# A change to a kernel

A Trainium2 kernel in raw Bass. Each change is traced through the code before it is run; then its result is given, and at the end why.

## The inputs

The reference program's inputs, by name, type and shape:

~~~text
L0_attn_hidden_states: float32 [4, 512, 512]
L0_attn_wq: float32 [512, 512]
L0_attn_bq: float32 [512]
L0_attn_wk: float32 [512, 512]
L0_attn_bk: float32 [512]
L0_attn_wv: float32 [512, 512]
L0_attn_bv: float32 [512]
L0_attn_wl: float32 [512, 512]
L0_attn_bl: float32 [512]
L0_ffn_w1: float32 [1376, 512]
L0_ffn_w2: float32 [1376, 512]
L0_ffn_w3: float32 [512, 1376]
~~~

## The kernel

This version passes the check below. Parts that the changes do not touch are left out, as marked.

~~~python
from contextlib import ExitStack
import numpy as np
import concourse.bass as bass
from concourse import mybir
F32 = mybir.dt.float32
F32R = mybir.dt.float32r
BF16 = mybir.dt.bfloat16
ALU = mybir.AluOpType
ACT = mybir.ActivationFunctionType
AX = mybir.AxisListType
P = 128
NF4 = np.array([-1.0, -0.6961928009986877, -0.5250730514526367, -0.39491748809814453,
                -0.28444138169288635, -0.18477343022823334, -0.09105003625154495, 0.0,
                0.07958029955625534, 0.16093020141124725, 0.24611230194568634,
                0.33791524171829224, 0.44070982933044434, 0.5626170039176941,
                0.7229568362236023, 1.0], dtype=np.float32)
BOUNDS = (NF4[:-1] + NF4[1:]) * np.float32(0.5)
LEVELS = len(BOUNDS)
QBLOCK = 64
EPS = 1e-5
TINY = 1.2e-38
STEEP = float(2.0 ** 64)
def level_bound(i):
    b = BOUNDS[i]
    return float(b if NF4[i + 1] > 0 else np.nextafter(b, np.float32(2.0), dtype=np.float32))
def layer_kernel(nc, x, wq, bq, wk, bk, wv, bv, w1, w2, w3, out):
    B, S, E = x.shape
    T = B * S
    KC = E // P
    H, D = 32, 16
    HID = w1.shape[0]
    NJ = -(-HID // P)
    HLAST = HID - (NJ - 1) * P
    TB = 256
    NB = T // TB
    NT = TB // P
    Q4 = 4
    TI = TB // Q4
    GI = 16
    NG = TI // GI
    Q_TERMS = [0, 0, 0, 1, 1, 2]
    K_TERMS = [0, 1, 2, 0, 1, 0]
    KS = D * len(Q_TERMS)
    JA = 5
    J_OF = [range(JA), range(JA, NJ)]
    BLOCKS_A = JA * P * E // (P * QBLOCK)
    BLOCKS_B = (HID - JA * P) * E // (P * QBLOCK)
    BLOCKS_3 = HID * E // (P * QBLOCK)
    NA, N_B, N3 = (-(-b // NB) for b in (BLOCKS_A, BLOCKS_B, BLOCKS_3))
    NJH = max(len(js) for js in J_OF)
    QN = 2 * NA + N3
    FA, FB = NA * QBLOCK, N_B * QBLOCK
    LATE = 2
    FIRST_B = (5, 4, 6)
    N_CONST = 5
    NY, NYF, NYB = 3, 2, 3
    xf = x.rearrange("b s e -> (b s) e")
    of = out.rearrange("b s e -> (b s) e")
    flat = [w.rearrange("a b -> (a b)") for w in (w1, w2, w3)]
    qk_d = nc.dram_tensor("qk_parts", [2, 3, E, T], BF16, kind="Internal").ap()
    v_d = nc.dram_tensor("v_feature_major", [E, T], F32, kind="Internal").ap()
    xT_d = nc.dram_tensor("x_feature_major", [E, T], F32, kind="Internal").ap()
    ctx_d = nc.dram_tensor("context_feature_major", [E, T], F32, kind="Internal").ap()
    x1_d = nc.dram_tensor("x1_feature_major", [E, T], F32, kind="Internal").ap()
    dq_d = nc.dram_tensor("dequantised", [3, HID * E], F32, kind="Internal").ap()
    def features(t, t0, n=TB):
        return t.rearrange("(c p) t -> p c t", p=P)[:, :, bass.ds(t0, n)]
    with ExitStack() as both, ExitStack() as first:
        def sb(name, shape, dt, stack=first):
            return stack.enter_context(nc.sbuf_tensor(name, shape, dt))
        def sem(name):
            return both.enter_context(nc.semaphore(name))
        def bank(name, n):
            return both.enter_context(nc.psum_tensor(name, [P, n, 512], F32))
        ident = sb("ident", [P, P], F32, both)
        ident_r = sb("ident_r", [P, P], F32R, both)
        unit = sb("unit", [P, QN], F32, both)
        half_neg = sb("half_neg", [P, NT], F32, both)
        bound_b = sb("bound_b", [P, LEVELS], F32, both)
        part = sb("part", [P, T // P, E], F32, both)
        def in_part(lo, hi):
            return part[:, lo:hi].rearrange("p a e -> p (a e)")
        ctx = in_part(0, 4)[0:Q4 * D].rearrange("p (h i) -> p h i", h=H)
        y1 = in_part(4, 6).rearrange("p (c t) -> p c t", c=KC)
        ctxT = in_part(6, 8).rearrange("p (c t) -> p c t", c=KC)
        diag1 = in_part(8, 9)[:, 0:NT * P].rearrange("p (k m) -> p k m", k=NT)
        mean1 = in_part(8, 9)[:, NT * P:NT * P + TB]
        ve1 = in_part(9, 10)[:, 0:NT]
        rstd1 = in_part(9, 10)[:, NT:2 * NT]
        ones = in_part(9, 10)[:, P:2 * P]
        mean_w = in_part(9, 10)[:, 2 * P:3 * P]
        vT = in_part(10, 12).rearrange("p (c t) -> p c t", c=KC)
        x_tok = part[:, 12:14]
        xT = in_part(14, 16).rearrange("p (c t) -> p c t", c=KC)
        first_b = in_part(10, 16)
        fb_w, fb_acc = first_b[:, 0:2 * FB], first_b[:, 2 * FB:4 * FB]
        fb_y = first_b[:, 4 * FB:(4 + 2 * NYF) * FB].rearrange("p (y f) -> p y f", y=NYF)
        w_h = sb("w_h", [P, 3, KC, E], F32R)
        w_l = sb("w_l", [P, 3, KC, E], F32R)
        bias = sb("bias", [P, 3, KC], F32)
        x_h = sb("x_h", [P, KC, TB], F32R)
        x_l = sb("x_l", [P, KC, TB], F32R)
        qk = sb("qk", [P, 2, KC, TB], F32)
        qk_part = sb("qk_part", [P, 2, 3, KC * TB], BF16)
        q_st = sb("q_st", [KS, H, TB], BF16)
        k_st = sb("k_st", [KS, H, TB], BF16)
        v_bd = sb("v_bd", [P, Q4, D, TI], F32)
        prob2 = sb("prob2", [P, 2, TI, H], F32)
        prob, probT = prob2[:, 0], prob2[:, 1]
        smax = sb("smax", [P, TI], F32)
        ssum = sb("ssum", [P, TI], F32)
        srec = sb("srec", [P, TI], F32)
        sq1 = ctxT
        nf_raw = sb("nf_raw", [P, QN * QBLOCK], F32)
        nf_w = sb("nf_w", [P, QN * QBLOCK], F32)
        nf_acc = sb("nf_acc", [P, QN * QBLOCK], F32)
        nf_y = sb("nf_y", [P, NY, QN * QBLOCK], F32)
        nf_max = sb("nf_max", [P, QN], F32)
        nf_den = sb("nf_den", [P, QN], F32)
        nf_rec = sb("nf_rec", [P, QN], F32)
        nf_scale = sb("nf_scale", [P, QN], F32)
        wst = prob2[:].rearrange("p a i h -> p a (i h)").rearrange("p a (m e) -> p a m e", e=E)
        first.close()
        f1_h = sb("f1_h", [P, 2, KC, NJ * P], F32R, both)
        f1_l = sb("f1_l", [P, 2, KC, NJ * P], F32R, both)
        f3_h = sb("f3_h", [P, NJ, E], F32R, both)
        f3_l = sb("f3_l", [P, NJ, E], F32R, both)
        NS = 5
        stg = sb("stg", [P, NS + 1, KC, P], F32, both)
        x1 = sb("x1", [P, KC, TB], F32, both)
        x1_h = sb("x1_h", [P, KC, TB], F32R, both)
        x1_l = sb("x1_l", [P, KC, TB], F32R, both)
        silu = sb("silu", [P, 2, TB], F32, both)
        hid = silu
        hid_h = sb("hid_h", [P, NJH, TB], F32R, both)
        hid_l = sb("hid_l", [P, NJH, TB], F32R, both)
        nb_w = sb("nb_w", [P, 2 * FB], F32, both)
        rest = stg[:].rearrange("p s c k -> p (s c k)")
        nb_y = rest[:, 0:NYB * 2 * FB].rearrange("p (y f) -> p y f", y=NYB)
        nb_acc = rest[:, NYB * 2 * FB:(NYB + 1) * 2 * FB]
        o_tok = rest[:, 0:NT * E].rearrange("p (k e) -> p k e", k=NT)
        nb_max = sb("nb_max", [P, 2 * N_B], F32, both)
        nb_den = sb("nb_den", [P, 2 * N_B], F32, both)
        nb_scale = sb("nb_scale", [P, 2 * N_B], F32, both)
        nb_rec = sb("nb_rec", [P, 2 * N_B], F32, both)
        st6 = sb("st6", [P, 2, 6], F32, both)
        mv = sb("mv", [P, 2, 2], F32, both)
        ve2 = sb("ve2", [P, 2], F32, both)
        rstd2 = sb("rstd2", [P, 2], F32, both)
        nmr2 = sb("nmr2", [P, 2], F32, both)
        ps_t = bank("ps_t", 2)
        ps_a = bank("ps_a", 2)
        ps_s = bank("ps_s", 2)
        ps_c = bank("ps_c", 2)
        s_const = sem("s_const")
        s_identr = sem("s_identr")
        s_bias = sem("s_bias")
        s_wload = [sem(f"s_wload{i}") for i in range(3)]
        s_wtr = sem("s_wtr")
        s_wh = sem("s_wh")
        s_wl = sem("s_wl")
        s_x = sem("s_x")
        s_xtr = sem("s_xtr")
        s_xT = sem("s_xT")
        s_xh = sem("s_xh")
        s_xl = sem("s_xl")
        s_proj = sem("s_proj")
        s_evac = sem("s_evac")
        s_part_h = sem("s_part_h")
        s_part_r = sem("s_part_r")
        s_part_m = sem("s_part_m")
        s_part_l = sem("s_part_l")
        s_st_q = sem("s_st_q")
        s_st_k = sem("s_st_k")
        s_st_v = sem("s_st_v")
        s_st_xT = sem("s_st_xT")
        s_ld_stack = sem("s_ld_stack")
        s_ld_v = sem("s_ld_v")
        s_score = sem("s_score")
        s_smax = sem("s_smax")
        s_ssub = sem("s_ssub")
        s_exp = sem("s_exp")
        s_ssum = sem("s_ssum")
        s_srec = sem("s_srec")
        s_norm = sem("s_norm")
        s_probT = sem("s_probT")
        s_pv = sem("s_pv")
        s_ctx = sem("s_ctx")
        s_st_ctx = sem("s_st_ctx")
        s_ld_ln = sem("s_ld_ln")
        s_y = sem("s_y")
        s_mean = sem("s_mean")
        s_mean_sb = sem("s_mean_sb")
        s_cen = sem("s_cen")
        s_sq = sem("s_sq")
        s_var = sem("s_var")
        s_ve = sem("s_ve")
        s_rstd = sem("s_rstd")
        s_diag = sem("s_diag")
        s_spread = sem("s_spread")
        s_spread_sb = sem("s_spread_sb")
        s_x1 = sem("s_x1")
        s_st_x1 = sem("s_st_x1")
        s_nld = sem("s_nld")
        s_nmax = sem("s_nmax")
        s_nden = sem("s_nden")
        s_nrec = sem("s_nrec")
        s_nscale = sem("s_nscale")
        s_nnorm = sem("s_nnorm")
        s_ny = sem("s_ny")
        s_nacc = sem("s_nacc")
        s_ndq = sem("s_ndq")
        s_nst = sem("s_nst")
        s_bld = sem("s_bld")
        s_bmax = sem("s_bmax")
        s_bden = sem("s_bden")
        s_brec = sem("s_brec")
        s_bnorm = sem("s_bnorm")
        s_bscale = sem("s_bscale")
        s_by = sem("s_by")
        s_bacc = sem("s_bacc")
        s_bdq = sem("s_bdq")
        s_bst = sem("s_bst")
        s_stg = [sem(f"s_stg{i}") for i in range(NS + 1)]
        s_pad = sem("s_pad")
        s_ftr = sem("s_ftr")
        s_fh = sem("s_fh")
        s_fl = sem("s_fl")
        s_x1ld = sem("s_x1ld")
        s_x1h = sem("s_x1h")
        s_x1l = sem("s_x1l")
        s_gu = sem("s_gu")
        s_silu = sem("s_silu")
        s_hid = sem("s_hid")
        s_hh = sem("s_hh")
        s_hl = sem("s_hl")
        s_down = sem("s_down")
        s_part = sem("s_part")
        s_sum = sem("s_sum")
        s_bn = sem("s_bn")
        s_mv = sem("s_mv")
        s_ve2 = sem("s_ve2")
        s_rstd2 = sem("s_rstd2")
        s_nmr2 = sem("s_nmr2")
        s_o = sem("s_o")
        s_out = [sem(f"s_out{k}") for k in range(NT)]
        def wait(eng, s, value):
            if not (isinstance(value, int) and value <= 0):
                eng.wait_ge(s, value)
        def waits(eng, *pairs):
            for s, v in pairs:
                if not isinstance(v, int):
                    eng.compute_val(v)
            for s, v in pairs:
                wait(eng, s, v)
        def hold(eng, s, value):
            eng.wait_ge(s_const, N_CONST)
            wait(eng, s, value)
        def phase_1_over(eng):
            eng.wait_ge(s_st_x1, 16 * NB)
            eng.wait_ge(s_nst, 3 * 16 * NB)
        def attention_over(eng):
            eng.wait_ge(s_pv, NG * NB)
            eng.wait_ge(s_nst, 3 * 16 * NB)
        def first_block(n):
            return isinstance(n, int) and n == 0
        def iterations(eng, body, between=lambda: None):
            body(0, True, False, False)
            body(1, True, True, False)
            with eng.Fori(2, NB) as n:
                body(n, True, True, True)
            body(NB, False, True, True)
            body(NB + 1, False, False, True, between)
        def start_of(n, count, blocks):
            lap = count * NB - blocks
            return 0 if isinstance(n, int) and n == 0 else (n * count - lap) * QBLOCK
        def rows_view(t, lo, hi):
            return t[lo * E:hi * E].rearrange("(p f) -> p f", p=P)
        PARTS = [(rows_view(flat[w], 0, hi), rows_view(dq_d[w], 0, hi), blocks, count, col)
                 for w, hi, blocks, count, col in ((0, JA * P, BLOCKS_A, NA, 0), (1, JA * P, BLOCKS_A, NA, FA),
                                                   (2, HID, BLOCKS_3, N3, 2 * FA))]
        PARTS_B = [(rows_view(flat[w], JA * P, HID), rows_view(dq_d[w], JA * P, HID), w * FB) for w in range(2)]
        def blocks_of(t):
            return t.rearrange("p (b k) -> p b k", k=QBLOCK)
        def slice_buffers(n):
            return (fb_w, fb_acc, fb_y, NYF) if isinstance(n, int) and n == 0 else (nb_w[:], nb_acc, nb_y, NYB)
        def gu(j):
            return (ps_a, ps_s)[(j // 2) % 2][:, j % 2]
# ... lines 289 to 307 left out
        def prep_bank(i):
            return ps_s[:, i % 2] if i % 4 < 2 else ps_a[:, i % 2]
# ... lines 310 to 315 left out
            def token(v):
                if not isinstance(v, int):
                    for size in (1, 2, 4):
                        sp.compute_val(v * size)
                return v
            def places(n):
                at = [start_of(n, count, blocks) for _, _, blocks, count, _ in PARTS]
                for v in at:
                    if not isinstance(v, int):
                        sp.compute_val(v * 4)
                return at
            def load_x(n):
                t0 = token(n * TB)
                wait(sp, s_xtr, n)
                sp.dma_start(x_tok[:], xf[bass.ds(t0, TB), :].rearrange("(k p) e -> p k e", p=P)
                             ).then_inc(s_x, 16)
            def load_slice(n):
                at = places(n)
                wait(sp, s_nnorm, n)
                for w, (src, _, _, count, col) in enumerate(PARTS):
                    sp.dma_start(nf_raw[:, col:col + count * QBLOCK],
                                 src[:, bass.ds(at[w], count * QBLOCK)]).then_inc(s_nld, 16)
# ... lines 338 to 341 left out
                def token(v):
                    if not known:
                        for size in (1, 2, 4):
                            sp.compute_val(v * size)
                    return v
# ... lines 347 to 433 left out
            def known(n):
                return isinstance(n, int)
            def offset(v):
                if not known(v):
                    sp.compute_val(v * 4)
                return v
            def load_x1(half, n):
                t0 = offset(n * TB)
                wait(sp, s_x1l, NB * half + n)
                sp.dma_start(x1[:], features(x1_d, t0)).then_inc(s_x1ld, 16)
            def load_slice_b(n):
                at = offset(start_of(n, N_B, BLOCKS_B))
                if not (known(n) and n == 1):
                    wait(sp, s_by, LEVELS * n)
                for src, _, col in PARTS_B:
                    sp.dma_start(slice_buffers(n)[0][:, col:col + FB], src[:, bass.ds(at, FB)]).then_inc(s_bld, 16)
            def store_slice(n):
                at = offset(start_of(n, N_B, BLOCKS_B))
                wait(sp, s_bdq, n + 1)
                for _, dst, col in PARTS_B:
                    sp.dma_start(dst[:, bass.ds(at, FB)], slice_buffers(n)[1][:, col:col + FB]).then_inc(s_bst, 16)
            def store(n):
                for k in range(NT):
                    t0 = offset(n * TB + k * P)
                    wait(sp, s_o, NT * n + k + 1)
                    sp.dma_start(of[bass.ds(t0, P), :], o_tok[:, k]).then_inc(s_out[k], 16)
            def begin():
                attention_over(sp)
                load_slice_b(0)
                load_x1(0, 0)
                stage(2 * NS)
# ... lines 465 to 518 left out
                def rest(i):
                    v = qk[:, i].rearrange("p c t -> p (c t)")
                    pool.wait_ge(s_part_h, 2 * n + i + 1)
                    pool.tensor_tensor(v, v, qk_part[:, i, 0], ALU.subtract).then_inc(s_part_r, 1)
                def low(i):
                    pool.wait_ge(s_part_m, 2 * n + i + 1)
                    pool.tensor_tensor(qk_part[:, i, 2], qk[:, i].rearrange("p c t -> p (c t)"),
                                       qk_part[:, i, 1], ALU.subtract).then_inc(s_part_l, 1)
# ... lines 527 to 550 left out
            def keep_scale_b(n):
                pool.wait_ge(s_bmax, n + 1)
                wait(pool, s_bdq, n)
                pool.tensor_tensor(nb_scale[:], nb_max[:], unit[:, 0:2 * N_B], ALU.mult).then_inc(s_bscale, 1)
            def dequantise_b(n):
                pool.wait_ge(s_bscale, n + 1)
                pool.wait_ge(s_bacc, LEVELS * (n + 1))
                v = blocks_of(slice_buffers(n)[1])
                pool.tensor_tensor(v, v, nb_scale[:].unsqueeze(2).to_broadcast([P, 2 * N_B, QBLOCK]), ALU.mult
                                   ).then_inc(s_bdq, 1)
            def low(half, n):
                nj = len(J_OF[half])
                done = len(J_OF[0]) * NB * half + nj * n
                for j in range(nj):
                    pool.wait_ge(s_hh, done + j + 1)
                    if j == 0:
                        wait(pool, s_down, NT * (NB * half + n))
                    pool.tensor_tensor(hid_l[:, j], hid[:, j % 2], hid_h[:, j].bitcast(F32), ALU.subtract
                                       ).then_inc(s_hl, 1)
            def split(half, n):
                before = len(J_OF[0]) * NB * half + len(J_OF[half]) * (n + 1)
                pool.wait_ge(s_x1h, NB * half + n + 2)
                wait(pool, s_gu, before)
                pool.tensor_tensor(x1_l[:], x1[:], x1_h[:].bitcast(F32), ALU.subtract).then_inc(s_x1l, 1)
            def rstd(n):
                for k in range(NT):
                    pool.wait_ge(s_ve2, NT * n + k + 1)
                    pool.tensor_tensor(rstd2[:, k:k + 1], ve2[:, k:k + 1], half_neg[:, 0:1], ALU.pow
                                       ).then_inc(s_rstd2, 1)
            def begin():
                keep_scale_b(0)
                split(0, -1)
            iterations(pool, body, begin)
            dequantise_b(0)
            def ffn(half, n, last=False):
                if not half and not last:
                    keep_scale_b(n + 1)
                low(half, n)
                if not (half and last):
                    split(half, n)
                if not half and not last:
                    dequantise_b(n + 1)
                if half:
                    rstd(n)
# ... lines 595 to 603 left out
        def _(act):
            act.wait_ge(s_const, N_CONST + 1 + LEVELS)
            act.activation(ident_r[:], ident[:], ACT.Copy).then_inc(s_identr, 1)
            def cut_x(n):
                wait(act, s_st_xT, 16 * n)
                act.wait_ge(s_xtr, n + 1)
                act.activation(xT[:].rearrange("p c t -> p (c t)"), ps_t[:].rearrange("p a b -> p (a b)"),
                               ACT.Copy).then_inc(s_xT, 1)
                act.wait_ge(s_xT, n + 1)
                wait(act, s_proj, 6 * n)
                act.activation(x_h[:], xT[:], ACT.Copy).then_inc(s_xh, 1)
# ... lines 615 to 621 left out
                def steep(lo, hi, unit):
                    for i in range(lo, hi):
                        if i == 0:
                            act.wait_ge(s_nnorm, unit + 1)
                        at = LEVELS * unit + i
                        wait(act, s_nacc, at - NY + 1)
                        act.activation(nf_y[:, i % NY], nf_w[:], ACT.Identity,
                                       bias=bound_b[:, i:i + 1], scale=STEEP).then_inc(s_ny, 1)
                step = [0]
                def some(k):
                    hi = min(step[0] + k, LEVELS - LATE)
                    steep(step[0], hi, n)
                    step[0] = hi
                def exp(g):
                    if att:
                        act.wait_ge(s_ssub, NG * (n - 1) + g + 1)
                        act.activation(prob[:, g * GI:(g + 1) * GI], prob[:, g * GI:(g + 1) * GI], ACT.Exp,
                                       scale=1.0 / float(np.sqrt(np.float32(D)))).then_inc(s_exp, 1)
# ... lines 640 to 651 left out
                    def middle(i):
                        act.wait_ge(s_part_r, 2 * n + i + 1)
                        act.activation(qk_part[:, i, 1], qk[:, i].rearrange("p c t -> p (c t)"), ACT.Copy
                                       ).then_inc(s_part_m, 1)
# ... lines 656 to 685 left out
                def out_of_psum(ready, copied):
                    if ln:
                        act.wait_ge(ready, n - 1)
                        act.activation(mean1, ps_t[:, 0, 0:TB], ACT.Copy).then_inc(copied, 1)
# ... lines 690 to 711 left out
            def prepare(stages):
                lo = prep_at[0]
                prep_at[0] = hi = min(lo + stages, len(prep))
                for i in range(lo, hi):
                    w, j = prep[i]
                    act.wait_ge(s_ftr, i + 1)
                    src = prep_bank(i)
                    if w < 2:
                        dst, src = f1_h[:, w, :, j * P:(j + 1) * P], src.rearrange("p (c k) -> p c k", c=KC)
                    else:
                        dst = f3_h[:, j]
                    act.activation(dst, src, ACT.Copy).then_inc(s_fh, 1)
            step_b = [0]
            def steep_b(steps, n):
                w, _, y, ring = slice_buffers(n)
                for i in range(step_b[0], min(step_b[0] + steps, LEVELS)):
                    if i == 0:
                        act.wait_ge(s_bnorm, n + 1)
                    wait(act, s_bacc, LEVELS * n + i - ring + 1)
                    act.activation(y[:, i % ring], w, ACT.Identity,
                                   bias=bound_b[:, i:i + 1], scale=STEEP).then_inc(s_by, 1)
                step_b[0] = min(step_b[0] + steps, LEVELS)
            def split(block_n, done):
                act.wait_ge(s_x1ld, 16 * (block_n + 1))
                wait(act, s_gu, done)
                act.activation(x1_h[:], x1[:], ACT.Copy).then_inc(s_x1h, 1)
            def between():
                if prep_at[0] == 0:
                    prepare(3)
                    split(0, 0)
                    prepare(3 * JA - 3)
                    steep_b(FIRST_B[0] + NYF, 0)
                else:
                    steep_b(FIRST_B[1], 0)
            iterations(act, body, between)
            steep_b(LEVELS, 0)
# ... lines 748 to 751 left out
                def some(k):
                    if not half and not last:
                        steep_b(k, n + 1)
                def high(j):
                    act.wait_ge(s_hid, done + j + 1)
                    if j == 0:
                        wait(act, s_down, NT * block_n)
                    act.activation(hid_h[:, j], hid[:, j % 2], ACT.Copy).then_inc(s_hh, 1)
# ... lines 760 to 796 left out
            def turn_x(n):
                pe.wait_ge(s_x, 16 * (n + 1))
                wait(pe, s_xT, n)
                for c in range(KC):
                    for k in range(NT):
                        t = pe.transpose(ps_t[:].rearrange("p a b -> p (a b)")[:, c * TB + k * P:c * TB + k * P + P],
                                         x_tok[:, k, c * P:(c + 1) * P], ident[:])
                t.then_inc(s_xtr, 1)
# ... lines 805 to 817 left out
            def three(dst, wh, wl, rh, rl, start, stop, skip=False):
                pe.matmul(dst, wh, rh, start=start, stop=False, skip_group_check=skip)
                pe.matmul(dst, wh, rl, start=False, stop=False, skip_group_check=skip)
                return pe.matmul(dst, wl, rh, start=False, stop=stop, skip_group_check=skip)
            def body(n, proj, att, ln, between=lambda: None):
                def scores(g):
                    b = n - 1
                    if not att:
                        return
                    wait(pe, s_ssub, NG * b + g - 1)
                    for i in range(GI):
                        for q in range(Q4):
                            s = q * TI + g * GI + i
                            t = pe.matmul(ps_s[32 * q:32 * q + 32, g % 2, i * H:(i + 1) * H],
                                          q_st[:, :, s], k_st[:, :, s], start=True, stop=True)
                    t.then_inc(s_score, 1)
                def project(u):
                    if not proj:
                        return
                    i, half = divmod(u, 2)
                    wait(pe, s_evac, 6 * n + u - 1)
                    for a in range(2):
                        m = 2 * half + a
                        for c in range(KC):
                            t = three(ps_a[:, u % 2, a * TB:a * TB + TB],
                                      w_h[:, i, c, m * P:(m + 1) * P], w_l[:, i, c, m * P:(m + 1) * P],
                                      x_h[:, c], x_l[:, c], c == 0, c == KC - 1)
                    t.then_inc(s_proj, 1)
# ... lines 846 to 935 left out
                def down(k, js):
                    for j in js:
                        if k == 0:
                            pe.wait_ge(s_hh, done + j + 1)
                            pe.wait_ge(s_hl, done + j + 1)
                        tok, chunk = slice(k * P, (k + 1) * P), J_OF[half][j]
                        t = three(ps_c[:, k], hid_h[:, j, tok], hid_l[:, j, tok], f3_h[:, chunk], f3_l[:, chunk],
                                  half == 1 and j == 0, j == nj - 1, skip=not half)
                    return t
# ... lines 945 to 963 left out
        def _(dve):
            def scales(n):
                dve.wait_ge(s_nld, 3 * 16 * (n + 1))
                wait(dve, s_nscale, n)
                dve.tensor_reduce(nf_max[:], blocks_of(nf_raw[:]), AX.X, ALU.max, apply_absolute_value=True
                                  ).then_inc(s_nmax, 1)
                dve.wait_ge(s_nmax, n + 1)
                dve.tensor_scalar(nf_den[:], nf_max[:], TINY, None, ALU.max).then_inc(s_nden, 1)
                dve.wait_ge(s_nden, n + 1)
                wait(dve, s_nnorm, n)
                dve.reciprocal(nf_rec[:], nf_den[:]).then_inc(s_nrec, 1)
# ... lines 975 to 996 left out
                def some(k):
                    if proj:
                        hi = min(step[0] + k, LEVELS - LATE)
                        lift(step[0], hi, n)
                        step[0] = hi
                b = n - 1
                def part_of(t, g):
                    return t[:, g * GI:(g + 1) * GI]
                def wide(t, g):
                    return part_of(t, g).unsqueeze(2).to_broadcast([P, GI, H])
                def biggest(g):
                    dve.wait_ge(s_score, NG * b + g + 1)
                    dve.tensor_reduce(part_of(smax, g), scores_of(g), AX.X, ALU.max).then_inc(s_smax, 1)
                def scores_of(g):
                    return ps_s[:, g % 2].rearrange("p (i t) -> p i t", t=H)
                def shift(g):
                    dve.wait_ge(s_smax, NG * b + g + 1)
                    dve.tensor_tensor(part_of(prob, g), scores_of(g), wide(smax, g), ALU.subtract
                                      ).then_inc(s_ssub, 1)
                def total(g):
                    dve.wait_ge(s_exp, NG * b + g + 1)
                    dve.tensor_reduce(part_of(ssum, g), part_of(prob, g), AX.X, ALU.add).then_inc(s_ssum, 1)
                def invert(g):
                    dve.wait_ge(s_ssum, NG * b + g + 1)
                    dve.reciprocal(part_of(srec, g), part_of(ssum, g)).then_inc(s_srec, 1)
                def normalise(g):
                    dve.wait_ge(s_srec, NG * b + g + 1)
                    dve.tensor_tensor(part_of(prob, g), part_of(prob, g), wide(srec, g), ALU.mult
                                      ).then_inc(s_norm, 1)
                def turn(g):
                    dve.wait_ge(s_norm, NG * b + g + 1)
                    if g == 0:
                        wait(dve, s_pv, NG * b)
                    dve.transpose(part_of(probT, g).rearrange("p i h -> p (i h)"),
                                  part_of(prob, g).rearrange("p i h -> p (i h)")).then_inc(s_probT, 1)
                def softmax():
                    for step, g in ((biggest, 0), (biggest, 1), (shift, 0), (shift, 1),
                                    (total, 0), (biggest, 2), (invert, 0), (shift, 2), (normalise, 0),
                                    (total, 1), (turn, 0), (biggest, 3), (invert, 1), (shift, 3), (normalise, 1), (some, proj),
                                    (total, 2), (turn, 1), (invert, 2), (total, 3), (normalise, 2), (some, proj),
                                    (invert, 3), (turn, 2), (normalise, 3)):
                        step(g)
                    if proj:
                        some(1)
                    turn(3)
# ... lines 1042 to 1086 left out
            def lift_b(steps, n):
# ... lines 1088 to 1099 left out
                step_b[0] = min(step_b[0] + steps, LEVELS)
            turns = iter(FIRST_B)
            def between():
                if prep_at[0] == 0:
                    scales_b(0)
                    prepare(3 * JA)
                lift_b(next(turns), 0)
# ... lines 1107 to 1111 left out
                def some(k):
                    if not half and not last:
                        lift_b(k, n + 1)
# ... lines 1115 to 1157 left out
_INS = ["L0_attn_hidden_states", "L0_attn_wq", "L0_attn_bq", "L0_attn_wk", "L0_attn_bk", "L0_attn_wv",
        "L0_attn_bv", "L0_ffn_w1", "L0_ffn_w2", "L0_ffn_w3"]
def kernel(**inputs):
# ... lines 1161 to 1164 left out
    for name in _INS:
        a = np.ascontiguousarray(inputs[name])
        arrays[f"in_{name}"] = a
        args.append(nc.dram_tensor(f"in_{name}", a.shape, mybir.dt.from_np(a.dtype), kind="ExternalInput").ap())
    shape = inputs["L0_attn_hidden_states"].shape
    args.append(nc.dram_tensor("out_0", shape, F32, kind="ExternalOutput").ap())
# ... lines 1171 to 1174 left out
~~~

## The check

Each version is built for the chip and then run in the instruction-level simulator with its race detector on. The run must end, and the outputs must be finite and agree with the reference within bounds. A version can fail by a data race, a semaphore race, a deadlock, NaN or inf, wrong values, a read of memory that it has not written, or a refusal by the build. The simulator fills memory that was never written with NaN and refuses most reads of bytes that still belong to an earlier tile.

## Change 1, to the kernel above

~~~diff
--- before.py
+++ after.py
@@ -51,7 +51,7 @@
     QN = 2 * NA + N3
     FA, FB = NA * QBLOCK, N_B * QBLOCK
     LATE = 2
-    FIRST_B = (5, 4, 6)
+    FIRST_B = (3, 6, 6)
     N_CONST = 5
     NY, NYF, NYB = 3, 2, 3
     xf = x.rearrange("b s e -> (b s) e")
~~~

### Trace

1. The diff has one hunk. `FIRST_B = (5, 4, 6)` becomes `(3, 6, 6)`. The printed users are the scalar queue (`steep_b(FIRST_B[0] + NYF, 0)`, `steep_b(FIRST_B[1], 0)`) and the vector queue (`turns = iter(FIRST_B)`, `lift_b(next(turns), 0)`). The places touched are `fb_y` (ring of `NYF` = 2), `fb_w`, `fb_acc`, `s_by` and `s_bacc`. No shape or allocation changes.

2. Totals. `LEVELS` = 15. On the vector side the cumulative goals were 5, 9, 15 and are now 3, 9, 15. The tuple still has three entries, so `next(turns)` is exhausted no sooner. Three calls still reach all 15 levels, which is what `pool.wait_ge(s_bacc, LEVELS * (n + 1))` needs for n = 0.

3. Scalar side. The first call did 5 + 2 = 7 steps and now does 3 + 2 = 5. The second did 4 and ended at 11; it now does 6 and ends at 11. A third call through the `else` would clamp at 15 either way, by `min(step_b[0] + steps, LEVELS)`. `steep_b(LEVELS, 0)` after the iterations finishes the remainder.

4. Can the scalar queue stall in the first call? Its wait is `wait(act, s_bacc, LEVELS * n + i - ring + 1)` with n = 0, ring = 2. Steps i = 0, 1 ask for values at or below 0 and are dropped. Steps i = 2, 3, 4 ask for 1, 2, 3. The first vector turn now lifts levels 0, 1, 2, so `s_bacc` can reach 3, exactly the need. The old pair was equally tight: i = 6 asked for 5. The `+ NYF` term keeps this matched.

5. Can the vector queue stall in its first turn? `lift_b` is partly left out, so its exact wait is not printed; consuming level i needs `s_by` at i + 1. Levels 0 to 2 need 3, and the scalar queue issues 5 in its first call, the fifth needing only level 2 accumulated. No circle.

6. Second call, step by step. Scalar i = 5 asks `s_bacc` ≥ 4. That is level 3, the first of the second vector turn, which needs `s_by` ≥ 4, already supplied by the first call's 5. Scalar i = 6 asks 5, from level 4, needing `s_by` ≥ 5, also supplied. Level 5 needs `s_by` ≥ 6, from i = 5. The alternation continues to scalar i = 10, asking 9, which is level 8, the last of the second turn (3 + 6 = 9). The end point 11 against 9 equals the old one.

7. Does work between the first and second calls depend on the old marks 5 and 7? At that point `s_bacc` ends at 3 and `s_by` at 5. Printed waits on these elsewhere are `load_slice_b`, with `wait(sp, s_by, LEVELS * n)`, zero for n = 0 and excluded for n = 1, and `dequantise_b`, issued after `iterations(pool, body, begin)`. Neither needs a mark inside 1 to 14. The `body` lines around the calls are partly left out; no printed line there waits on either semaphore.

8. Could moving levels 3 and 4 into the second turn make a new cross-engine cycle? Both queues already met in the second call: the old scalar i = 7 waited for level 5, and the old vector turn needed `s_by` up to 9, with 7 supplied. Whatever layernorm work precedes the second calls therefore already had to finish without the partner's second call. The new first calls require a subset of the former handshakes, and after the second calls the positions are identical.

9. Ring reuse. `y[:, i % ring]` for i = 5 overwrites slot 1, last read for level 3; the wait for 4 covers that read. For i = 6 slot 0 held level 4; the wait for 5 covers it. These guards depend on i alone, not on where a call splits. Increments sit on the activation itself, and the Trainium skill's PSUM page says engine-attached updates fire on completion.

10. Could `fb_y`, in `part` columns 10 to 15, now collide with layernorm buffers? The last block's `y1`, `ctxT`, `mean1`, `rstd1` lie in columns 4 to 9, apart from `first_b`. `x_tok`, `xT`, `vT` share columns 10 to 15, but the first write is still in the same first call; only later writes move later. By the third turn 15 levels are done as before, so later `part` writers see the same finish point.

11. Values: each level is added once and in order, whatever the split. The riskiest new access is the write of `fb_y` slot 0 at i = 4 in the first call, closed by `s_bacc` ≥ 3 and the third lift of the first turn. The forecast is a pass; the left-out `lift_b` and `body` lines carry the residual doubt.

Verdict before the run: it passes the check (chance of passing: 95 in 100).

### Result

The version passed the check.

## Why change 1 passed

A near version deadlocked:

~~~text
DeadlockException: Deadlock detected!
simulate(): machine quiescent with 48 timeline(s) still parked — deadlock:
  core 0 I-1432: parked on SemWait { wait: SyncWait { sync_type: semaphore, id: 168, ant_name: Some("s_bacc"), wait_mode: sem_ge_imm, wait_value: Some(12), wait_reg: None }, receive_overhead_ns: 8 }
  core 0 I-3691: parked on SemWait { wait: SyncWait { sync_type: semaphore, id: 186, ant_name: Some("s_hid"), wait_mode: sem_ge_imm, wait_value: Some(1), wait_reg: None }, receive_overhead_ns: 29 }
[cut]
~~~

From that version to this one:

~~~diff
--- before.py
+++ after.py
@@ -52,5 +52,5 @@
     FA, FB = NA * QBLOCK, N_B * QBLOCK
     LATE = 2
-    FIRST_B = (1, 4, 6)
+    FIRST_B = (3, 6, 6)
     N_CONST = 5
     NY, NYF, NYB = 3, 2, 3
~~~

The easiest place to break is the sum of `FIRST_B`. The vector queue lifts slice 0 through `lift_b(next(turns), 0)`, so three turns give 3 + 6 + 6 = 15 = `LEVELS`. The old tuple gave 5 + 4 + 6 = 15. The scalar queue's own step count does not depend on the sum, because `steep_b(LEVELS, 0)` after `iterations` issues whatever remains; those steps still wait on `s_bacc`, which the vector turns supply.

The near version has 1 + 4 + 6 = 11. Scalar step i waits on `s_bacc` for i - `NYF` + 1, so step 13 asks for 12, the value in the message. Eleven lifts meet steps up to 12 only. The scalar queue therefore parks at I-1432. Likely the vector queue has moved on to feed-forward work that needs later scalar output. The message also shows a wait for `s_hid` at 1, so no `hid` has been produced; it does not name that waiter's engine.

The deciding rule comes from the code: the last scalar step, 14, asks for `s_bacc` at 13, and `dequantise_b(0)` on the Pool queue asks for all 15, so the vector turns must supply all `LEVELS` accumulations. The body of `lift_b` and the places where `between` is called are left out, but the value 12 fits this count. The first marks are also safe: five scalar steps need `s_bacc` at 3, which the first turn supplies.

On a chip. No chip run of this version is shown, and a pass in the simulator leaves that open.

The trace in hindsight. The forecast was right. Step 2 decided it: the goals 3, 9, 15 end at `LEVELS`, and the near run shows that an end at 11 is too few. Step 3 correctly gives the scalar ends as 5, 11, 15.

Step 11 is wrong to call the write at i = 4 in the first call new: the old first call ran i = 0 to 6 and made that write under the same wait. The forecast does not rest on it. Steps 5 to 8 and 10 lean on left-out parts of `lift_b` and `body`. Step 9 cites the increment on the activation, which is `s_by`; the ring guard uses `s_bacc`, incremented in the left-out `lift_b`.

The pass settles for the simulator the doubt in step 8 about a new cycle and the one in step 10 about sharing `part`.

To carry over. When a tuple splits one engine's fixed number of steps over several calls, check that its sum still equals the full count, then check each prefix against the partner's ring wait; a partner with its own catch-up call does not make up for a short sum.
